# A change to a kernel

A Trainium2 kernel in raw Bass for eight cores. Each change is traced through the code before it is run; then its result is given, and at the end why.

## The inputs

From the reference program:

~~~python
kernel_name = 'mk_seq_postln_d1_jaxref_r8_ed8a14'
~~~

The reference program's inputs, by name, type and shape, before any split over the cores:

~~~text
L0_attn_hidden_states: float32 [2, 1024, 512]
L0_attn_Wq: float32 [4096, 512]
L0_attn_Wk: float32 [1024, 512]
L0_attn_Wv: float32 [1024, 512]
L0_attn_Wo: float32 [512, 4096]
L0_ffn_W_base: float32 [512, 512]
L0_ffn_b_base: float32 [512]
L0_ffn_W_router: float32 [8, 512]
L0_ffn_b_router: float32 [8]
L0_ffn_lora_A: float32 [8, 512, 16]
L0_ffn_lora_B: float32 [8, 16, 512]
~~~

## The kernel

This version passes the check below. Parts that the changes do not touch are left out, as marked.

~~~python
from contextlib import ExitStack
import concourse.bass as bass
from concourse import mybir
from concourse.alu_op_type import AluOpType as ALU
ACT = mybir.ActivationFunctionType
AX = mybir.AxisListType
F32 = mybir.dt.float32
F32R = mybir.dt.float32r
BF16 = mybir.dt.bfloat16
P = 128
N_CORES = 8
EPS = 1e-5
# ... lines 13 to 15 left out
BANK = 512
def attention_ffn(nc, xT, x, wq, wk, wv, wo, b_base, b_router, cosT, sinT, edges, inv_ranks, out):
    I, _, E = x.shape
    G = wo.shape[0]
    C = E // P
    S = cosT.shape[1]
    T = S // P
    D = P
    H = wo.shape[1] * 2
    TV = T - 1
    KEYS = TV * P
    HP = H * P
    BLOCK = 32
    BLOCKS = P // BLOCK
    NEXP = b_router.shape[0]
    R = P
    RANK = R // NEXP
    SCALE = float(D) ** -0.5
    STEPS = G * I
# ... lines 35 to 39 left out
    rope_order = list(start_rope)
    for s in range(STEPS):
        what, n = ("q", s // 2 + 1) if s % 2 == 0 else ("k", s // 2 + 2)
        if n < G:
            rope_order += [(what, n, 0), (what, n, 1)]
    rope_at = {unit: r for r, unit in enumerate(rope_order)}
    def step_rope(s, half):
        if s < 0:
            return None
        return rope_at.get(("q", s // 2 + 1, half) if s % 2 == 0 else ("k", s // 2 + 2, half))
    MOVED_STEPS = range(1, STEPS - 4)
    def has_moved(s):
        return s in MOVED_STEPS
    def moved_until(s):
        return len([j for j in MOVED_STEPS if j < s])
# ... lines 55 to 58 left out
    def is_light(s):
        return step_rope(s, 0) is None
    def step_value(s):
        return s + 4 if s + 4 < 4 * PAIRS else None
    start_splits = [("wk", 0, 0), ("wv", 0, 0), ("wq", 0, 0), ("wq", 0, 1), ("wk", 1, 0), ("wq", 1, 0), ("wq", 1, 1),
                    ("wv", 1, 0)]
    step_splits = []
    for s in range(STEPS):
        n, todo = s // 2, []
        if s == STEPS - 3:
            todo += [("wo", G - 1, 0), ("wo", G - 1, 1)]
# ... lines 70 to 76 stand in the diff
            todo.append(("wv", s // 4 + 2, 0))
        step_splits.append(todo)
    split_order = start_splits + sum(step_splits, [])
    load_at = {w: i for i, w in enumerate(split_order)}
    FIRST_SPLITS = [(("wk", 0, 0), slice(0, 1)), (("wk", 0, 0), slice(1, C)),
# ... lines 82 to 87 stand in the diff
            return ctx.enter_context(nc.sbuf_tensor(name, shape, dt))
        def sem(name):
            return ctx.enter_context(nc.semaphore(name))
        x_hi, x_lo = sb("x_hi", [P, C, S], F32R), sb("x_lo", [P, C, S], F32R)
        y = sb("y", [P, I, E])
        k_hi, k_lo = sb("k_hi", [P, 2, S], F32R), sb("k_lo", [P, 2, S], F32R)
        q_hi, q_lo = sb("q_hi", [P, H, I, P], F32R), sb("q_lo", [P, H, I, P], F32R)
# ... lines 95 to 97 left out
        oT_hi, oT_lo = sb("oT_hi", [P, HP], F32R), sb("oT_lo", [P, HP], F32R)
# ... lines 99 to 103 left out
        rope_a, rope_s = sb("rope_a", [P, 2, BANK]), sb("rope_s", [P, 2, BANK])
        cos_sb, sin_sb = sb("cos_sb", [P, S]), sb("sin_sb", [P, S])
        mask = sb("mask", [P, I, KEYS], BF16)
        ident, ident_r = sb("ident", [P, P]), sb("ident_r", [P, P], F32R)
# ... lines 108 to 120 left out
        ps_s = ctx.enter_context(nc.psum_tensor("ps_s", [P, 2, 2 * BANK], F32))
        ps_t = ctx.enter_context(nc.psum_tensor("ps_t", [P, 2, BANK], F32))
        ps_o = ctx.enter_context(nc.psum_tensor("ps_o", [P, BANK], F32))
# ... lines 124 to 131 stand in the diff
        tables_in = [sem("tables_in0"), sem("tables_in1")]
        consts_in, edges_in = sem("consts_in"), sem("edges_in")
        k_chunk_in, v_chunks_in = sem("k_chunk_in"), sem("v_chunks_in")
        cleared, warmed, built = sem("cleared"), sem("warmed"), sem("built")
        xt_in = [sem(f"xt_in{i}") for i in range(len(X_PIECES))]
        y_in = sem("y_in")
        stage_in = [sem("stage_in0"), sem("stage_in1")]
        w_hi_done, w_split = sem("w_hi_done"), sem("w_split")
# ... lines 140 to 147 stand in the diff
        inverted, normed = sem("inverted"), sem("normed")
        pT_ready, pT_hi_done, pT_split = sem("pT_ready"), sem("pT_hi_done"), sem("pT_split")
        blocks_turned, moved, pM_hi_done, pM_split = (sem("blocks_turned"), sem("moved"), sem("pM_hi_done"),
                                                      sem("pM_split"))
        o_ready, oT_hi_done, oT_split = sem("o_ready"), sem("oT_hi_done"), sem("oT_split")
        wo_ready, y_added = sem("wo_ready"), sem("y_added")
        ln1_stats, ln1_mean, ln1_std, ln1_rstd, ln1_shift, ln1_done = (
            sem("ln1_stats"), sem("ln1_mean"), sem("ln1_std"), sem("ln1_rstd"), sem("ln1_shift"), sem("ln1_done"))
        y_turned, y_hi_done, y_split = sem("y_turned"), sem("y_hi_done"), sem("y_split")
        base_summed, end_hi_done, end_split = sem("base_summed"), sem("end_hi_done"), sem("end_split")
# ... lines 158 to 168 left out
        def weight(kind, n, half):
            if kind == "wk":
                return wk_hi[:], wk_lo[:], (C, D)
            if kind == "wv":
                return wv_hi[:], wv_lo[:], (C, 2 * D)
            if kind == "wq":
                cut = slice(half * 2 * D, (half + 1) * 2 * D)
                return wq_hi[:, :, cut], wq_lo[:, :, cut], (C, 2 * D)
            cut = slice(half * 2, half * 2 + 2)
            hi, lo = wo_of(n)
            return hi[:, cut], lo[:, cut], (2, E)
        def split_done(w):
            if w in split_first:
                return first_split, len(split_first) - split_first[::-1].index(w)
            return w_split, split_on_pool.index(w) + 1
        def raw_weights(w):
            a, b = weight(*w)[2]
            return stage[load_at[w] % 2][:, 0:a * b].rearrange("p (a b) -> p a b", a=a)
        def loaded(w):
            return stage_in[load_at[w] % 2], 16 * (load_at[w] // 2 + 1)
        def own(table):
            return table.rearrange("p (t k) -> p t k", k=P)[:, 0:T:T - 1, :]
# ... lines 191 to 193 left out
        def rope_bank(r):
            return startup_bank(r) if r < 6 else ps_m[:]
# ... lines 196 to 214 left out
        def _(sp):
            def load(i):
                kind, n, half = split_order[i]
                src = {"wq": wq, "wk": wk, "wv": wv, "wo": wo}[kind]
                src = src[n, half] if kind in ("wq", "wo") else src[n]
                if i >= 2:
                    sp.wait_ge(*split_done(split_order[i - 2]))
                sp.dma_start(stage[i % 2][:, 0:src.shape[1]], src).then_inc(stage_in[i % 2], 16)
            def load_x(i):
                half, cut = X_PIECES[i][0], slice(*X_PIECES[i][1:])
                sp.dma_start(x_raw[:, half, cut], xT[half][:, cut]).then_inc(xt_in[i], 16)
            def load_tables(half):
                cut = slice(half * BANK, (half + 1) * BANK)
                sp.dma_start(cos_sb[:, cut], cosT[:, cut]).then_inc(tables_in[half], 16)
                sp.dma_start(sin_sb[:, cut], sinT[:, cut]).then_inc(tables_in[half], 16)
            def move(s):
# ... lines 231 to 237 stand in the diff
                        sp.dma_start(p_moved[to, :, rows], p_blocks[rows, :, to]).then_inc(moved, 16)
            sp.dma_start(stage[0][:, 0:D], wk[0][:, 0:D]).then_inc(k_chunk_in, 16)
            load_x(0)
            sp.dma_start(stage[0][:, D:C * D], wk[0][:, D:C * D]).then_inc(stage_in[0], 16)
            for i in range(1, 4):
                load_x(i)
            sp.dma_start(stage[1][:, 0:C * D], wv[0][:, 0:C * D]).then_inc(v_chunks_in, 16)
            sp.dma_start(stage[1][:, C * D:], wv[0][:, C * D:]).then_inc(stage_in[1], 16)
# ... lines 246 to 267 left out
            for i in range(I):
                for a, part in enumerate(PARTS[i]):
                    sp.wait_ge(*((ln2_done, i + 1), (ln2_last, 1))[a])
                    sp.dma_start(out[i][:, part], y[:, i, part]).then_inc(stored, 16)
            sp.wait_ge(stored, 16 * parts_until(I))
        @block.gpsimd
        def _(pool):
# ... lines 275 to 309 stand in the diff
                hi, lo, src = ENDS[j]
                pool.wait_ge(s_ready, (STEPS - I) * H)
                if j == 2:
                    pool.wait_ge(y_added, STEPS - 2)
                else:
                    pool.wait_ge(consts_in, 16 * 3)
                nc.gpsimd.tensor_scalar(hi, src, 1.0, 1.0, ALU.mult, ALU.mult).then_inc(end_hi_done, 1)
                pool.wait_ge(end_hi_done, j + 1)
                nc.gpsimd.tensor_tensor(lo, src, hi.bitcast(F32), ALU.subtract).then_inc(end_split, 1)
            nc.gpsimd.memset(ident[:], 0.0).then_inc(built, 1)
# ... lines 320 to 333 left out
            for i in range(I):
                for e, at in enumerate((0, KEYS - P)):
                    first = (i * 2 + e) * P
                    nc.gpsimd.tensor_scalar(mask[:, i, at:at + P], p[:, 0, 0, first:first + P], 1.0, 1.0,
                                            ALU.mult, ALU.mult).then_inc(built, 1)
            split(*split_order[5])
            for h in range(H):
                norm(0, h)
# ... lines 342 to 360 stand in the diff
        def _(pe):
            def three(out_, a_hi, a_lo, b_hi, b_lo, first, last):
                nc.tensor.matmul(out_, a_hi, b_hi, start=first, stop=False)
                nc.tensor.matmul(out_, a_hi, b_lo, start=False, stop=False)
                return nc.tensor.matmul(out_, a_lo, b_hi, start=False, stop=last)
            def project(r):
                what, n, half = rope_order[r]
                bank = rope_bank(r)
# ... lines 369 to 388 left out
            def project_v(u):
                if u:
                    pe.wait_ge(*split_done(("wv", u // 4, 0)))
                bank = value_bank(u)
# ... lines 393 to 399 left out
                mm.then_inc(v_proj, 1)
            def scores(s, h):
                n, i, u = s // I, s % I, s * H + h
                if h % 2 == 0:
                    pe.wait_ge(qk_split, rope_at[("q", n, h // 2)] + 1)
# ... lines 405 to 411 stand in the diff
                    mm = three(ps_s[:, h % 2, col * P:(col + cnt) * P], q_hi[:, h, i, :], q_lo[:, h, i, :],
                               k_hi[:, n % 2, cut], k_lo[:, n % 2, cut], True, True)
                mm.then_inc(s_ready, 1)
            def turn_p(s, t):
                k = turned_until(s) + t
# ... lines 417 to 423 stand in the diff
                    mm = nc.tensor.transpose(ps_t[:, k % 2, h * P:(h + 1) * P], p[:, s % 2, h, t * P:(t + 1) * P],
                                             ident[:])
                mm.then_inc(pT_ready, 1)
            def times_v(s, t):
                k, j, n = turned_until(s) + t, KEYS_FROM[s % I] + t, s // I
                if t == 0:
                    if s % 4 == 0:
                        pe.wait_ge(v_split, 4 * (s // 4 + 1))
                    if s == STEPS - 1:
                        pe.wait_ge(masked, STEPS * H)
                    elif s:
                        pe.wait_ge(oT_split, s)
                cut = slice(n % 2 * D, (n % 2 + 1) * D)
                v = (slice(None), n // 2 % 2, j, cut)
                of_moved = has_moved(s) and t == TV - 1
                hi, lo = (pM_hi[:], pM_lo[:]) if of_moved else (pT_hi[:, k % 2, :], pT_lo[:, k % 2, :])
                pe.wait_ge(*((pM_hi_done, moved_until(s) + 1) if of_moved else (pT_hi_done, k + 1)))
                nc.tensor.matmul(out_bank(s), v_hi[v], hi, start=t == 0, stop=False)
                nc.tensor.matmul(out_bank(s), v_lo[v], hi, start=False, stop=False)
                pe.wait_ge(*((pM_split, moved_until(s) + 1) if of_moved else (pT_split, k + 1)))
                mm = nc.tensor.matmul(out_bank(s), v_hi[v], lo, start=False, stop=t == TV - 1)
                if t == TV - 1:
# ... lines 446 to 452 stand in the diff
                pe.wait_ge(*split_done(("wo", s // I, 1)))
                w_hi, w_lo = wo_of(s // I)
                for h in range(H):
# ... lines 456 to 533 left out
            project(4)
            scores(0, 0)
            scores(0, 1)
# ... lines 537 to 545 stand in the diff
                more = s + 1 < STEPS
# ... lines 547 to 555 stand in the diff
                    scores(s + 1, 1)
                if more and s and not is_light(s):
                    times_wo(s - 1)
# ... lines 559 to 561 left out
                times_v(s, 0)
                turn_p(s, 2)
                if not more:
# ... lines 565 to 587 stand in the diff
                turn_p(s, 5)
                if s == STEPS - 1:
                    turn_y(0, 0)
# ... lines 591 to 593 left out
                if value is not None:
                    pe.wait_ge(v_split, value + 1)
# ... lines 596 to 612 left out
            base(1, range(C // 2))
            turn_gated(1)
            base(1, range(C // 2, C))
# ... lines 616 to 631 stand in the diff
                src = rope_a[:, r % 2, :]
                if what == "k":
                    if n >= 2:
                        act.wait_ge(s_ready, (n - 1) * I * H)
                    nc.scalar.copy(k_hi[:, n % 2, half * BANK:(half + 1) * BANK], src).then_inc(qk_hi_done, 1)
                else:
                    if n:
                        act.wait_ge(s_ready, (n * I - 1) * H + 2 * half + 2)
                    nc.scalar.copy(q_hi[:, 2 * half:2 * half + 2], src.rearrange("p (h a t) -> p h a t", h=2, a=I))\
                        .then_inc(qk_hi_done, 1)
            def v_high(u):
                pair, j = u // 4, u % 4
                act.wait_ge(v_proj, u + 1)
                if pair >= 2:
                    act.wait_ge(o_ready, 4 * (pair - 1))
                nc.scalar.copy(v_hi[:, pair % 2, 2 * j:2 * j + 2, :], value_bank(u).rearrange("p (t d) -> p t d", t=2))\
                    .then_inc(v_hi_done, 1)
            def exp(s, h):
                act.wait_ge(negated, s * H + h + 1)
                nc.scalar.activation(p[:, s % 2, h, :], p[:, s % 2, h, :], ACT.Exp, bias=neg_max[:, s % 2, h:h + 1],
                                     scale=SCALE, accum_out=row_sum[:, s % 2, h:h + 1]).then_inc(exp_done, 1)
            def p_high(s, t):
                k = turned_until(s) + t
                act.wait_ge(pT_ready, k + 1)
# ... lines 656 to 663 stand in the diff
            def x_high(i):
                half, cut = X_PIECES[i][0], slice(*X_PIECES[i][1:])
                act.wait_ge(xt_in[i], 16)
                nc.scalar.copy(x_hi[:, cut, half * BANK:(half + 1) * BANK], x_raw[:, half, cut]).then_inc(xh_done, 1)
            def weights_high(j):
# ... lines 669 to 674 stand in the diff
                                     scale=rstd[:, 1:2]).then_inc(ln1_last, 1)
            def std_1(i):
                act.wait_ge(ln1_mean, i + 1)
# ... lines 678 to 687 left out
            def y_high(i, a):
                act.wait_ge(y_turned, parts_until(i, a) + 1)
                nc.scalar.copy(x_hi[:, chunks_of(i, a), i * P:(i + 1) * P],
                               turned(i, a).rearrange("p (c t) -> p c t", t=P)).then_inc(y_hi_done, 1)
            def g_high(i):
                act.wait_ge(g_turned, i + 1)
                nc.scalar.copy(q_hi[:, i, 0, :], inner_bank(i)[:, 0:P]).then_inc(g_hi_done, 1)
# ... lines 695 to 697 left out
            for i in range(1, 4):
                x_high(i)
            weights_high(2)
# ... lines 701 to 719 stand in the diff
            qk_high(4)
            v_high(2)
            qk_high(5)
# ... lines 723 to 779 stand in the diff
            shifted_1()
            y_high(1, 0)
            y_high(1, 1)
# ... lines 783 to 787 left out
        def _(dve):
            def x_low(i):
                half, cut = X_PIECES[i][0], slice(*X_PIECES[i][1:])
                dst = (slice(None), cut, slice(half * BANK, (half + 1) * BANK))
# ... lines 792 to 794 left out
            def weights_low(j):
                w, cut = FIRST_SPLITS[j]
                hi, lo, _ = weight(*w)
# ... lines 798 to 831 stand in the diff
                dve.wait_ge(rope_sin, r + 1)
                nc.vector.tensor_tensor(rope_a[:, r % 2, :], rope_a[:, r % 2, :], rope_s[:, r % 2, :], ALU.add)\
                    .then_inc(rope_sum, 1)
            def qk_low(r):
                what, n, half = rope_order[r]
                dve.wait_ge(rope_sum, r + 1)
                dve.wait_ge(qk_hi_done, r + 1)
                src = rope_a[:, r % 2, :]
                if what == "k":
                    dst = (slice(None), n % 2, slice(half * BANK, (half + 1) * BANK))
                    nc.vector.tensor_tensor(k_lo[dst], src, k_hi[dst].bitcast(F32), ALU.subtract)\
                        .then_inc(qk_split, 1)
                else:
                    dst = (slice(None), slice(2 * half, 2 * half + 2))
                    nc.vector.tensor_tensor(q_lo[dst], src.rearrange("p (h a t) -> p h a t", h=2, a=I),
                                            q_hi[dst].bitcast(F32), ALU.subtract).then_inc(qk_split, 1)
            def v_low(u):
                pair, j = u // 4, u % 4
                dst = (slice(None), pair % 2, slice(2 * j, 2 * j + 2))
# ... lines 851 to 853 left out
            def mask_max(s, h):
                u, j = s * H + h, s % 2
                dve.wait_ge(s_ready, u + 1)
                nc.vector.tensor_tensor_reduce(p[:, j, h, :], ps_s[:, h % 2, 0:KEYS], mask[:, s % I, :], 1.0, MASKED,
                                               ALU.add, ALU.max, row_max[:, j, h:h + 1]).then_inc(masked, 1)
                dve.wait_ge(masked, u + 1)
                nc.vector.tensor_scalar(neg_max[:, j, h:h + 1], row_max[:, j, h:h + 1], -SCALE, None, ALU.mult)\
                    .then_inc(negated, 1)
            def invert(s, h):
                dve.wait_ge(exp_done, s * H + h + 1)
                nc.vector.reciprocal(row_inv[:, s % 2, h:h + 1], row_sum[:, s % 2, h:h + 1]).then_inc(inverted, 1)
            def p_low(s, t):
                k = turned_until(s) + t
                dve.wait_ge(pT_hi_done, k + 1)
                nc.vector.tensor_tensor(pT_lo[:, k % 2, :], ps_t[:, k % 2, :], pT_hi[:, k % 2, :].bitcast(F32),
# ... lines 869 to 876 stand in the diff
            def add_y(s):
                dve.wait_ge(wo_ready, s + 1)
                if s >= I:
                    dve.wait_ge(y_added, s - 1)
                nc.vector.tensor_tensor(y[:, s % I, :], ps_m[:], y[:, s % I, :], ALU.add).then_inc(y_added, 1)
            def stats_1(i):
                for a in range(len(PARTS[i])):
                    if i == 0:
                        dve.wait_ge(y_added, STEPS - 1)
# ... lines 886 to 962 left out
            qk_low(2)
            rope(3)
            dve.wait_ge(built, BUILT)
# ... lines 966 to 982 stand in the diff
            qk_low(5)
            v_low(3)
            dve.wait_ge(y_in, 16)
# ... lines 986 to 998 stand in the diff
                    mask_max(s + 1, 0)
                p_low(s, 1)
# ... lines 1001 to 1006 stand in the diff
                    invert(s + 1, 1)
# ... lines 1008 to 1061 stand in the diff
            gate(0)
            stats_1(1)
            g_low(0)
            normalise_1(1)
# ... lines 1066 to 1079 left out
def kernel(**inputs):
# ... lines 1081 to 1084 left out
    x, wq, wk, wv, wo = (a["L0_attn_" + k] for k in ("hidden_states", "Wq", "Wk", "Wv", "Wo"))
    B, S, E = x.shape
    D = 128
    G, C, T = wk.shape[0] // D, E // P, S // P
    I = B * S // N_CORES // P
    PER = N_CORES // B
    lora_a = a["L0_ffn_lora_A"]
    NEXP, _, RANK = lora_a.shape
# ... lines 1093 to 1097 left out
    down[NEXP * RANK:NEXP * RANK + NEXP] = a["L0_ffn_W_router"]
    exponent = (np.arange(0, D, 2, dtype=np.float32) / np.float32(D)).astype(np.float32)
    power = np.power(10000.0, exponent.astype(np.float64)).astype(np.float32)
# ... lines 1101 to 1107 stand in the diff
    from_last = np.where(col <= row, np.float32(0), np.float32(MASKED)).astype(np.float32)
    shared = {
        "wq": np.concatenate([laid(wq, G, 2), laid(a["L0_ffn_W_base"], 1, 2)], 0),
# ... lines 1111 to 1117 left out
    for core in range(N_CORES):
        b, quarter = core // PER, core % PER
        first = quarter * I * P
        order = np.roll(np.arange(S), -(first + P))
        xb = x[b]
        ins = {
# ... lines 1124 to 1127 left out
            "cosT": cosT[:, order], "sinT": sinT[:, order],
            "edges": np.concatenate([from_next if quarter < PER - 1 else clear, from_last,
                                     from_next, from_last if quarter > 0 else clear], 1),
# ... lines 1131 to 1137 stand in the diff
    out = np.empty((B, S, E), np.float32)
    for core in range(N_CORES):
        b, first = core // PER, core % PER * I * P
# ... lines 1141 to 1144 left out
~~~

## The check

Each version is built for the chip and then run in the instruction-level simulator with its race detector on. The run must end, and the outputs must be finite and agree with the reference within bounds. A version can fail by a data race, a semaphore race, a deadlock, NaN or inf, wrong values, a read of memory that it has not written, or a refusal by the build. The simulator fills memory that was never written with NaN and refuses most reads of bytes that still belong to an earlier tile.

## Change 1, to the kernel above

~~~diff
--- before.py
+++ after.py
@@ -70,7 +70,7 @@
         elif s == STEPS - 2:
             todo += [("wq", G, 0), ("wq", G, 1)]
         elif s % 2 == 0:
-            todo += [("wo", n, 0), ("wo", n, 1), ("wk", n + 2, 0)]
+            todo += [("wk", n + 2, 0), ("wo", n, 0), ("wo", n, 1)]
         elif n + 2 < G:
             todo += [("wq", n + 2, 0), ("wq", n + 2, 1)]
         if s % 4 == 3 and s // 4 + 2 <= PAIRS:
@@ -82,6 +82,7 @@
                     (("wv", 0, 0), slice(0, C // 2)), (("wv", 0, 0), slice(C // 2, C))]
     split_first = [w for w, _ in FIRST_SPLITS]
     split_on_pool = [w for w in split_order if w not in split_first]
+    high_on_act = [w for w in sum(step_splits, []) if w[:2] != ("wq", G)]
     ctx = ExitStack()
     with ctx:
         def sb(name, shape, dt=F32):
@@ -124,8 +125,9 @@
         ps_m = ctx.enter_context(nc.psum_tensor("ps_m", [P, BANK], F32))
         p_flat = p[:, :, :, :].rearrange("p a h k -> p (a h k)")
         x_raw = p_flat[:, 2 * H * KEYS - C * S:].rearrange("p (a c t) -> p a c t", a=2, c=C)
-        p_blocks, p_moved = (b[:, 1, :].rearrange("p (h k) -> p h k", h=H) for b in (rope_a, rope_s))
-        pM_hi, pM_lo = oT_hi, oT_lo
+        p_blocks, p_moved = sb("p_blocks", [P, H, P]), sb("p_moved", [P, H, P])
+        pM_hi, pM_lo = sb("pM_hi", [P, HP], F32R), sb("pM_lo", [P, HP], F32R)
+        moved_flat = p_moved[:].rearrange("p h k -> p (h k)")
         gated = rope_a
         rest_hi, rest_lo = k_hi[:, G % 2, 0:E], k_lo[:, G % 2, 0:E]
         bias_hi, bias_lo = k_hi[:, G % 2, E:2 * E], k_lo[:, G % 2, E:2 * E]
@@ -140,8 +142,7 @@
         first_hi_done, first_split = sem("first_hi_done"), sem("first_split")
         xh_done, xl_done = sem("xh_done"), sem("xl_done")
         proj_ready = sem("proj_ready")
-        rope_cos, rope_swapped, rope_sin, rope_sum = (sem("rope_cos"), sem("rope_swapped"), sem("rope_sin"),
-                                                      sem("rope_sum"))
+        rope_cos, rope_sin, rope_sum = sem("rope_cos"), sem("rope_sin"), sem("rope_sum")
         qk_hi_done, qk_split = sem("qk_hi_done"), sem("qk_split")
         v_proj, v_hi_done, v_split = sem("v_proj"), sem("v_hi_done"), sem("v_split")
         s_ready, masked, negated, exp_done = sem("s_ready"), sem("masked"), sem("negated"), sem("exp_done")
@@ -231,7 +232,6 @@
                 sp.wait_ge(blocks_turned, moved_until(s) + 1)
                 if moved_until(s):
                     sp.wait_ge(pM_split, moved_until(s))
-                sp.wait_ge(rope_sum, step_rope(s - 1, 1) + 1)
                 for a in range(BLOCKS):
                     for b in range(BLOCKS):
                         rows, to = slice(a * BLOCK, (a + 1) * BLOCK), slice(b * BLOCK, (b + 1) * BLOCK)
@@ -275,35 +275,54 @@
             def split(kind, n, half):
                 hi, lo, _ = weight(kind, n, half)
                 src = raw_weights((kind, n, half))
-                if kind == "wk" and n:
-                    pool.wait_ge(proj_ready, rope_at[("k", n - 1, 1)] + 1)
-                if kind == "wq" and n:
-                    pool.wait_ge(proj_ready, rope_at[("q", n - 1, half)] + 1)
-                if kind == "wv" and n:
-                    pool.wait_ge(v_proj, 4 * n)
-                if kind == "wo" and n == G - 1:
-                    pool.wait_ge(proj_ready, len(rope_order))
-                elif kind == "wo" and n:
-                    pool.wait_ge(wo_ready, 2 * n)
-                pool.wait_ge(*loaded((kind, n, half)))
-                if kind == "wq" and n == G:
-                    for j in range(2):
-                        diagonal = src[:, 2 * half + j, j * P:(j + 1) * P]
-                        nc.gpsimd.tensor_tensor(diagonal, diagonal, ident[:], ALU.add).then_inc(base_summed, 1)
-                    pool.wait_ge(base_summed, 2 * (half + 1))
-                nc.gpsimd.tensor_scalar(hi, src, 1.0, 1.0, ALU.mult, ALU.mult).then_inc(w_hi_done, 1)
-                pool.wait_ge(w_hi_done, split_done((kind, n, half))[1])
+                if (kind, n, half) in high_on_act:
+                    pool.wait_ge(w_hi_done, split_done((kind, n, half))[1])
+                else:
+                    if kind == "wk" and n:
+                        pool.wait_ge(proj_ready, rope_at[("k", n - 1, 1)] + 1)
+                    if kind == "wv" and n:
+                        pool.wait_ge(v_proj, 4 * n)
+                    if kind == "wq" and n:
+                        pool.wait_ge(proj_ready, rope_at[("q", n - 1, half)] + 1)
+                    pool.wait_ge(*loaded((kind, n, half)))
+                    if kind == "wq" and n == G:
+                        pool.wait_ge(base_summed, half + 1)
+                    nc.gpsimd.tensor_scalar(hi, src, 1.0, 1.0, ALU.mult, ALU.mult).then_inc(w_hi_done, 1)
+                    pool.wait_ge(w_hi_done, split_done((kind, n, half))[1])
                 a = lo.shape[1] // 2
                 nc.gpsimd.tensor_tensor(lo[:, :a], src[:, :a], hi[:, :a].bitcast(F32), ALU.subtract)
                 nc.gpsimd.tensor_tensor(lo[:, a:], src[:, a:], hi[:, a:].bitcast(F32), ALU.subtract)\
                     .then_inc(w_split, 1)
+            def add_ident(half):
+                src = raw_weights(("wq", G, half))
+                pool.wait_ge(*loaded(("wq", G, half)))
+                for j in range(2):
+                    diagonal = src[:, 2 * half + j, j * P:(j + 1) * P]
+                    ins = nc.gpsimd.tensor_tensor(diagonal, diagonal, ident[:], ALU.add)
+                ins.then_inc(base_summed, 1)
+            def rotated(r):
+                pool.wait_ge(rope_sin, r + 1)
+                nc.gpsimd.tensor_tensor(rope_a[:, r % 2, :], rope_a[:, r % 2, :], rope_s[:, r % 2, :], ALU.add)\
+                    .then_inc(rope_sum, 1)
+            def qk_low(r):
+                what, n, half = rope_order[r]
+                pool.wait_ge(qk_hi_done, r + 1)
+                src = rope_a[:, r % 2, :]
+                if what == "k":
+                    dst = (slice(None), n % 2, slice(half * BANK, (half + 1) * BANK))
+                    nc.gpsimd.tensor_tensor(k_lo[dst], src, k_hi[dst].bitcast(F32), ALU.subtract)\
+                        .then_inc(qk_split, 1)
+                else:
+                    dst = (slice(None), slice(2 * half, 2 * half + 2))
+                    nc.gpsimd.tensor_tensor(q_lo[dst], src.rearrange("p (h a t) -> p h a t", h=2, a=I),
+                                            q_hi[dst].bitcast(F32), ALU.subtract).then_inc(qk_split, 1)
             def norm(s, h):
                 pool.wait_ge(inverted, s * H + h + 1)
                 nc.gpsimd.tensor_scalar(p[:, s % 2, h, :], p[:, s % 2, h, :], row_inv[:, s % 2, h:h + 1], 1.0,
                                         ALU.mult, ALU.mult).then_inc(normed, 1)
             def moved_low(s):
                 pool.wait_ge(pM_hi_done, moved_until(s) + 1)
-                nc.gpsimd.tensor_tensor(pM_lo[:], rope_s[:, 1, :], pM_hi[:].bitcast(F32), ALU.subtract)\
+                nc.gpsimd.tensor_tensor(pM_lo[:], moved_flat, pM_hi[:].bitcast(F32), ALU.subtract)\
                     .then_inc(pM_split, 1)
             ENDS = ((bias_hi, bias_lo, bb[:]), (br_hi[:], br_lo[:], br[:]), (rest_hi, rest_lo, y[:, 1, :]))
             def split_end(j):
@@ -342,19 +361,39 @@
             split(*split_order[6])
             split(*split_order[7])
             for s in range(STEPS):
+                more = s + 1 < STEPS
+                before, first, second = step_rope(s - 1, 1), step_rope(s, 0), step_rope(s, 1)
+                late = second if step_value(s) is None else None
                 todo = list(step_splits[s])
-                for h in range(H):
-                    if s + 1 < STEPS:
-                        norm(s + 1, h)
-                    if h == H - 1 and has_moved(s):
-                        moved_low(s)
-                    if h and todo and not is_light(s):
-                        split(*todo.pop(0))
+                if before is not None and step_value(s - 1) is not None:
+                    rotated(before)
+                if before is not None:
+                    qk_low(before)
+                if todo and not is_light(s):
+                    split(*todo.pop(0))
+                if more:
+                    norm(s + 1, 0)
+                    norm(s + 1, 1)
+                if todo and not is_light(s):
+                    split(*todo.pop(0))
+                if more:
+                    norm(s + 1, 2)
+                if first is not None:
+                    rotated(first)
+                    qk_low(first)
+                if has_moved(s):
+                    moved_low(s)
+                if more:
+                    norm(s + 1, 3)
+                if late is not None:
+                    rotated(late)
                 if s == STEPS - 2:
                     split_end(0)
                     split_end(1)
+                    add_ident(0)
                     split(*todo.pop(0))
                     split_end(2)
+                    add_ident(1)
                 for w in todo:
                     split(*w)
         @block.tensor
@@ -405,7 +444,7 @@
                 if u >= 2:
                     pe.wait_ge(masked, u - 1)
                 else:
-                    pe.wait_ge(rope_cos, 3 + u)
+                    pe.wait_ge(rope_sin, 3 + u)
                     pe.wait_ge(v_split, 1 + u)
                 for col, cnt in ((0, 4), (4, 3)):
                     cut = slice((KEYS_FROM[i] + col) * P, (KEYS_FROM[i] + col + cnt) * P)
@@ -417,7 +456,7 @@
                 if t == 0:
                     pe.wait_ge(normed, (s + 1) * H)
                 if k < 2:
-                    pe.wait_ge(rope_cos, 5 + k)
+                    pe.wait_ge(rope_sin, 5 + k)
                 else:
                     pe.wait_ge(pT_split, k - 1)
                 for h in range(H):
@@ -446,7 +485,7 @@
                     mm.then_inc(o_ready, 1)
             def times_wo(s):
                 if step_rope(s, 1) is not None:
-                    pe.wait_ge(rope_cos, step_rope(s, 1) + 1)
+                    pe.wait_ge(rope_sin, step_rope(s, 1) + 1)
                 else:
                     pe.wait_ge(y_added, s)
                 pe.wait_ge(oT_hi_done, s + 1)
@@ -537,9 +576,9 @@
             project(5)
             scores(0, 2)
             scores(0, 3)
-            pe.wait_ge(rope_cos, 1)
+            pe.wait_ge(rope_sin, 1)
             project_v(2)
-            pe.wait_ge(rope_cos, 2)
+            pe.wait_ge(rope_sin, 2)
             project_v(3)
             pe.wait_ge(built, IDENT_BUILT)
             for s in range(STEPS):
@@ -547,9 +586,8 @@
                 first, value, second = step_rope(s, 0), step_value(s), step_rope(s, 1)
                 if s:
                     times_v(s - 1, TV - 2)
+                    times_v(s - 1, TV - 1)
                 turn_p(s, 0)
-                if s:
-                    times_v(s - 1, TV - 1)
                 turn_p(s, 1)
                 if more:
                     scores(s + 1, 0)
@@ -565,23 +603,23 @@
                     times_wo(s - 1)
                 if more:
                     scores(s + 1, 2)
-                times_v(s, 1)
                 if first is not None and s:
                     pe.wait_ge(y_added, s)
                     project(first)
+                times_v(s, 1)
                 turn_p(s, 3)
                 if more and is_light(s):
                     scores(s + 1, 3)
                 times_v(s, 2)
-                if more and not is_light(s):
-                    scores(s + 1, 3)
                 turn_p(s, 4)
                 if first is not None:
-                    pe.wait_ge(rope_cos, first + 1)
+                    pe.wait_ge(rope_sin, first + 1)
                     if value is not None:
                         project_v(value)
                     else:
                         project(second)
+                if more and not is_light(s):
+                    scores(s + 1, 3)
                 times_v(s, 3)
                 if more and is_light(s):
                     times_wo(s - 1)
@@ -616,16 +654,6 @@
             up(1)
         @block.scalar
         def _(act):
-            def swap(r):
-                act.wait_ge(proj_ready, r + 1)
-                if r >= 2:
-                    act.wait_ge(rope_sum, r - 1)
-                after = (r - len(start_rope)) // 2
-                if r >= len(start_rope) and r % 2 and has_moved(after):
-                    act.wait_ge(pM_split, moved_until(after) + 1)
-                bank = rope_bank(r)
-                nc.scalar.copy(rope_s[0:D // 2, r % 2, :], bank[D // 2:D, :])
-                nc.scalar.copy(rope_s[D // 2:D, r % 2, :], bank[0:D // 2, :]).then_inc(rope_swapped, 1)
             def qk_high(r):
                 what, n, half = rope_order[r]
                 act.wait_ge(rope_sum, r + 1)
@@ -656,8 +684,8 @@
                 nc.scalar.copy(pT_hi[:, k % 2, :], ps_t[:, k % 2, :]).then_inc(pT_hi_done, 1)
             def moved_high(s):
                 act.wait_ge(moved, 16 * BLOCKS * BLOCKS * (moved_until(s) + 1))
-                act.wait_ge(wo_ready, s)
-                nc.scalar.copy(pM_hi[:], rope_s[:, 1, :]).then_inc(pM_hi_done, 1)
+                act.wait_ge(o_ready, s)
+                nc.scalar.copy(pM_hi[:], moved_flat).then_inc(pM_hi_done, 1)
             def o_high(s):
                 act.wait_ge(o_ready, s + 1)
                 nc.scalar.copy(oT_hi[:], out_bank(s)).then_inc(oT_hi_done, 1)
@@ -669,6 +697,20 @@
                 w, cut = FIRST_SPLITS[j]
                 act.wait_ge(*((k_chunk_in, 16), loaded(w), (v_chunks_in, 16), loaded(w))[j])
                 nc.scalar.copy(weight(*w)[0][:, cut], raw_weights(w)[:, cut]).then_inc(first_hi_done, 1)
+            def split_high(kind, n, half):
+                hi, _, _ = weight(kind, n, half)
+                if kind == "wk":
+                    act.wait_ge(proj_ready, rope_at[("k", n - 1, 1)] + 1)
+                elif kind == "wq":
+                    act.wait_ge(proj_ready, rope_at[("q", n - 1, half)] + 1)
+                elif kind == "wv":
+                    act.wait_ge(v_proj, 4 * n)
+                elif n == G - 1:
+                    act.wait_ge(proj_ready, len(rope_order))
+                elif n:
+                    act.wait_ge(wo_ready, 2 * n)
+                act.wait_ge(*loaded((kind, n, half)))
+                nc.scalar.copy(hi, raw_weights((kind, n, half))).then_inc(w_hi_done, 1)
             def shifted_1():
                 act.wait_ge(ln1_shift, 1)
                 nc.scalar.activation(y[:, 1, PARTS[1][1]], first_sum(1, 1), ACT.Identity, bias=shift[:],
@@ -701,19 +743,13 @@
             weights_high(3)
             x_high(4)
             x_high(5)
-            swap(0)
             v_high(0)
             qk_high(0)
             v_high(1)
-            swap(1)
-            swap(2)
             qk_high(1)
-            swap(3)
             qk_high(2)
-            swap(4)
             qk_high(3)
             exp(0, 0)
-            swap(5)
             exp(0, 1)
             exp(0, 2)
             exp(0, 3)
@@ -723,57 +759,55 @@
             v_high(3)
             for s in range(STEPS):
                 more = s + 1 < STEPS
-                before, first, value, second = step_rope(s - 1, 1), step_rope(s, 0), step_value(s), step_rope(s, 1)
-                if before is not None and step_value(s - 1) is not None:
-                    swap(before)
+                before, first, value = step_rope(s - 1, 1), step_rope(s, 0), step_value(s)
+                todo = [w for w in step_splits[s] if w in high_on_act]
                 p_high(s, 0)
                 p_high(s, 1)
                 if s:
                     o_high(s - 1)
+                if todo and not is_light(s):
+                    split_high(*todo.pop(0))
                 if before is not None:
                     qk_high(before)
                 if more:
                     exp(s + 1, 0)
-                if more and s and not is_light(s):
+                if more and not is_light(s):
                     exp(s + 1, 1)
                 p_high(s, 2)
-                if s == 0:
-                    exp(s + 1, 1)
-                    swap(first)
                 if more and is_light(s):
                     exp(s + 1, 1)
-                if first is not None and s:
-                    swap(first)
+                if todo and not is_light(s):
+                    split_high(*todo.pop(0))
                 p_high(s, 3)
-                if more and s and not is_light(s):
-                    exp(s + 1, 2)
-                if s == 0:
+                if more and not is_light(s):
                     exp(s + 1, 2)
                 if s == STEPS - 1:
                     std_1(0)
                 if more and is_light(s):
                     exp(s + 1, 2)
                 p_high(s, 4)
-                if more and s:
+                if first is not None and s:
+                    qk_high(first)
+                if more and is_light(s):
                     exp(s + 1, 3)
                 if s == STEPS - 2:
                     act.wait_ge(exp_done, STEPS * H)
                     nc.scalar.activation(std2[:, 0:1], eps[:], ACT.Sqrt)
                 if value is not None:
                     v_high(value)
-                if first is not None:
+                if s == 0:
                     qk_high(first)
-                if s == 0:
-                    exp(s + 1, 3)
                 p_high(s, 5)
-                if value is None and second is not None:
-                    swap(second)
-                if s == STEPS - 1:
-                    y_high(0, 0)
                 if has_moved(s):
                     moved_high(s)
                 else:
                     p_high(s, 6)
+                if more and not is_light(s):
+                    exp(s + 1, 3)
+                for w in todo:
+                    split_high(*w)
+                if s == STEPS - 1:
+                    y_high(0, 0)
             o_high(STEPS - 1)
             g_high(0)
             std_1(1)
@@ -798,34 +832,24 @@
                 dve.wait_ge(first_hi_done, j + 1)
                 nc.vector.tensor_tensor(lo[:, cut], raw_weights(w)[:, cut], hi[:, cut].bitcast(F32), ALU.subtract)\
                     .then_inc(first_split, 1)
-            def times_cos(r):
+            def times_tables(r):
                 what, n, half = rope_order[r]
-                dve.wait_ge(rope_swapped, r + 1)
+                upper, lower = slice(0, D // 2), slice(D // 2, D)
+                dve.wait_ge(proj_ready, r + 1)
                 if r >= 2:
                     dve.wait_ge(qk_split, r - 1)
                 if what == "k":
-                    nc.vector.tensor_tensor(rope_a[:, r % 2, :], rope_bank(r), cos_sb[:, half * BANK:(half + 1) * BANK],
-                                            ALU.mult).then_inc(rope_cos, 1)
+                    to_cos, to_sin, bank = rope_a[:, r % 2, :], rope_s[:, r % 2, :], rope_bank(r)
+                    cos, sin = (table[:, half * BANK:(half + 1) * BANK] for table in (cos_sb, sin_sb))
                 else:
-                    heads = "p (h a t) -> p h a t"
-                    nc.vector.tensor_tensor(rope_a[:, r % 2, :].rearrange(heads, h=2, a=I),
-                                            rope_bank(r).rearrange(heads, h=2, a=I),
-                                            own(cos_sb[:]).unsqueeze(1).broadcast_to([P, 2, I, P]), ALU.mult)\
-                        .then_inc(rope_cos, 1)
-            def times_sin(r):
-                what, n, half = rope_order[r]
-                dve.wait_ge(rope_swapped, r + 1)
-                if what == "k":
-                    s = rope_s[:, r % 2, :]
-                    nc.vector.tensor_tensor(s, s, sin_sb[:, half * BANK:(half + 1) * BANK], ALU.mult)\
-                        .then_inc(rope_sin, 1)
-                else:
-                    s = rope_s[:, r % 2, :].rearrange("p (h a t) -> p h a t", h=2, a=I)
-                    sn = own(sin_sb[:]).unsqueeze(1).broadcast_to([P, 2, I, P])
-                    nc.vector.tensor_tensor(s, s, sn, ALU.mult).then_inc(rope_sin, 1)
+                    to_cos, to_sin, bank = (b.rearrange("p (h a t) -> p h a t", h=2, a=I)
+                                            for b in (rope_a[:, r % 2, :], rope_s[:, r % 2, :], rope_bank(r)))
+                    cos, sin = (own(table[:]).unsqueeze(1).broadcast_to([P, 2, I, P]) for table in (cos_sb, sin_sb))
+                nc.vector.tensor_tensor(to_cos, bank, cos, ALU.mult).then_inc(rope_cos, 1)
+                nc.vector.tensor_tensor(to_sin[upper], bank[lower], sin[lower], ALU.mult)
+                nc.vector.tensor_tensor(to_sin[lower], bank[upper], sin[upper], ALU.mult).then_inc(rope_sin, 1)
             def rope(r):
-                times_cos(r)
-                times_sin(r)
+                times_tables(r)
                 rotated(r)
             def rotated(r):
                 dve.wait_ge(rope_cos, r + 1)
@@ -869,8 +893,8 @@
                                         ALU.subtract).then_inc(pT_split, 1)
             def turn_blocks(s):
                 dve.wait_ge(normed, (s + 1) * H)
-                dve.wait_ge(qk_split, step_rope(s - 1, 1) + 1)
-                nc.vector.transpose(p_blocks, p[:, s % 2, :, KEYS - P:]).then_inc(blocks_turned, 1)
+                dve.wait_ge(moved, 16 * BLOCKS * BLOCKS * moved_until(s))
+                nc.vector.transpose(p_blocks[:], p[:, s % 2, :, KEYS - P:]).then_inc(blocks_turned, 1)
             def o_low(s):
                 dve.wait_ge(oT_hi_done, s + 1)
                 nc.vector.tensor_tensor(oT_lo[:], out_bank(s), oT_hi[:].bitcast(F32), ALU.subtract).then_inc(oT_split, 1)
@@ -966,17 +990,15 @@
             mask_max(0, 0)
             qk_low(3)
             mask_max(0, 1)
-            times_cos(4)
+            times_tables(4)
             invert(0, 0)
             mask_max(0, 2)
             invert(0, 1)
             mask_max(0, 3)
-            times_cos(5)
             invert(0, 2)
-            times_sin(4)
+            rotated(4)
             invert(0, 3)
-            rotated(4)
-            times_sin(5)
+            times_tables(5)
             qk_low(4)
             rotated(5)
             v_low(2)
@@ -986,13 +1008,13 @@
             for s in range(STEPS):
                 more = s + 1 < STEPS
                 before, first, value, second = step_rope(s - 1, 1), step_rope(s, 0), step_value(s), step_rope(s, 1)
-                if before is not None and step_value(s - 1) is not None:
-                    rope(before)
+                late = second if value is None else None
+                before = None if s and step_value(s - 1) is None else before
+                if before is not None:
+                    times_tables(before)
                 p_low(s, 0)
                 if s:
                     o_low(s - 1)
-                if before is not None:
-                    qk_low(before)
                 if has_moved(s):
                     turn_blocks(s)
                 if more:
@@ -1001,6 +1023,8 @@
                 if more:
                     mask_max(s + 1, 1)
                     invert(s + 1, 0)
+                if s == 0:
+                    times_tables(first)
                 if more and s and not is_light(s):
                     add_y(s - 1)
                 if more and s and not is_light(s):
@@ -1008,54 +1032,41 @@
                 p_low(s, 2)
                 if s == 0:
                     invert(s + 1, 1)
-                    times_cos(first)
                 if not more:
                     add_y(s - 1)
                     stats_1(0)
-                if more and s:
+                if more:
                     mask_max(s + 1, 2)
-                    if first is not None:
-                        times_cos(first)
-                    else:
+                    if first is None:
                         invert(s + 1, 1)
+                if first is not None and s:
+                    times_tables(first)
                 p_low(s, 3)
-                if more and s and not is_light(s):
-                    invert(s + 1, 2)
-                if s == 0:
-                    mask_max(s + 1, 2)
-                    times_sin(first)
-                    rotated(first)
+                if more and not is_light(s):
                     invert(s + 1, 2)
                 if s == STEPS - 1:
                     normalise_1(0)
-                if more:
+                if more and is_light(s):
                     mask_max(s + 1, 3)
+                    invert(s + 1, 2)
+                p_low(s, 4)
                 if more and is_light(s):
-                    invert(s + 1, 2)
-                if first is not None and s:
-                    times_sin(first)
-                    rotated(first)
-                p_low(s, 4)
-                if more and s:
                     invert(s + 1, 3)
                 if value is not None:
                     v_low(value)
-                if first is not None:
-                    qk_low(first)
-                if s == 0:
-                    invert(s + 1, 3)
+                if more and not is_light(s):
+                    mask_max(s + 1, 3)
                 if more and is_light(s):
                     add_y(s - 1)
                 p_low(s, 5)
+                if more and not is_light(s):
+                    invert(s + 1, 3)
                 if s == STEPS - 1:
                     y_low(0, 0)
-                if value is None and second is not None:
-                    times_cos(second)
                 if not has_moved(s):
                     p_low(s, 6)
-                if value is None and second is not None:
-                    times_sin(second)
-                    rotated(second)
+                if late is not None:
+                    times_tables(late)
             o_low(STEPS - 1)
             dve.wait_ge(consts_in, 16 * 3)
             sparsemax(0)
@@ -1101,7 +1112,7 @@
     inverse = (np.float32(1.0) / power).astype(np.float32)
     angle = (np.arange(S, dtype=np.float32)[None, :] * inverse[:, None]).astype(np.float64)
     cos, sin = np.cos(angle).astype(np.float32), np.sin(angle).astype(np.float32)
-    cosT, sinT = np.concatenate([cos, cos], 0), np.concatenate([-sin, sin], 0)
+    cosT, sinT = np.concatenate([cos, cos], 0), np.concatenate([sin, -sin], 0)
     row, col = np.arange(P)[:, None], np.arange(P)[None, :]
     clear = np.zeros((P, P), np.float32)
     from_next = np.where(col >= row, np.float32(0), np.float32(MASKED)).astype(np.float32)
@@ -1131,7 +1142,7 @@
             "inv_ranks": np.float32(1) / np.arange(1, NEXP + 1, dtype=np.float32),
         }
         cores.append({k: np.ascontiguousarray(v) for k, v in ins.items()})
-    nc = bacc.Bacc("TRN2", target_bir_lowering=False, num_devices=1)
+    nc = bacc.Bacc("TRN2", target_bir_lowering=False, num_devices=1, dynamic_dma_scratch_size=1024)
     program(nc, cores[0], (I, P, E))
     r = run_bass_kernel_spmd(nc, [{f"in_{k}": v for k, v in ins.items()} for ins in cores],
                              core_ids=list(range(N_CORES)))
~~~

### Trace

1. Hunks in order.
   - `wk` moves ahead of `wo` in even steps' split lists.
   - `high_on_act` is added.
   - `p_blocks`, `p_moved`, `pM_hi` and `pM_lo` get their own SBUF.
   - `rope_swapped` goes, and `move` loses its `rope_sum` wait.
   - Pool `split` is divided: ACT's `split_high` writes the high halves and increments `w_hi_done`. `add_ident`, `rotated` and `qk_low` are added on Pool.
   - The Pool step loop is reordered.
   - PE waits change from `rope_cos` to `rope_sin`, with reorders of `times_v`, `scores` and `project`.
   - ACT loses `swap`; `moved_high` waits `o_ready`.
   - DVE gets `times_tables`; `turn_blocks` waits `moved`; its loop is reordered.
   - `sinT` signs flip, and the DMA scratch becomes 1024.

2. Space. With H=4 and P=128, each new buffer is 512 fp32 = 2 KiB, so 8 KiB in all. The Trainium skill's SBUF page puts the default DMA scratch at 16 KiB per partition, so 1024 bytes returns about 15 KiB. Net use falls. The printed DMAs go out on SP, which needs no software ring.

3. Rope arithmetic. Formerly `rope_s[0:64] = bank[64:128]` was multiplied by `-sin`. Now `to_sin[upper] = bank[lower] * sin[lower]`, and the lower half of the new table is `-sin`. The other half gives `bank[upper] * sin`. Values agree. Each instruction has one PSUM input and one SBUF input, both from the same start partition, so both are legal for VectorE.

4. Does dropping the `rope_cos` wait on Pool expose `rope_a`? `rotated(r)` waits `rope_sin >= r+1`, incremented by a DVE instruction behind the cosine product in the same strict FIFO. For reuse, `times_tables(r)` waits `qk_split >= r-1`, meaning unit r-2 is split, hence rotated and copied. Closed.

5. `rope_sum` and `qk_split` now have two incrementing engines. DVE supplies units 0 to 5. Pool's first is unit 6, behind `rope_sin >= 7`. DVE issues `times_tables(6)` in step 0, behind `rotated(5)` and `qk_low(5)`. Pool's `qk_low(6)` follows `qk_hi_done >= 7`, which follows `rope_sum >= 7`. The handover is ordered.

6. Moved block. `moved_high(s)` waits `o_ready >= s`, so `times_v(s-1, 6)` has read the old `pM_hi`. `moved_low` waits `pM_hi_done`. The DMA into `p_moved` waits `pM_split` of the earlier move, and `turn_blocks` waits for all earlier DMA increments before rewriting `p_blocks`. At s=1 both counts are 0 and nothing is live. Closed.

7. Deadlock in a middle step, s=6. ACT does `p_high` 0 and 1, `o_high(5)`, `split_high(wk,5)`, `qk_high(before)`. Pool does `rotated(before)` first, so `qk_high` is served; DVE issued its tables at the top of the step. `split_high(wo,3,0)` waits `wo_ready >= 6`, which `times_wo(5)` supplies before PE's `turn_p(6,2)`, with no need of that ACT item. `exp(7,3)` follows `moved_high`; Pool reaches `moved_low(6)` before `norm(7,3)`. No cycle in printed lines. In the last roped steps `rotated(late)` waits for DVE's final `times_tables(late)`, which needs `exp(s+1,3)` but nothing later from Pool. At STEPS-2 Pool does `add_ident(0)` before splitting half 0, then `add_ident(1)`; the thresholds 1 and 2 fit.

8. `w_hi_done`. `split_on_pool` drops `wk 0` and `wv 0`, leaving start splits `wq00, wq01, wk1, wq10, wq11, wv1` with thresholds 1 to 6. All six are Pool's: `tensor_scalar(...).then_inc(w_hi_done, 1)` then `pool.wait_ge(w_hi_done, k)`. The next, `wk 2`, has threshold 7 and is raised by ACT.

9. Can ACT's first increment arrive before Pool's sixth? After `norm(0, h)` Pool runs `split(*split_order[6])` (threshold 5) and `split(*split_order[7])` (threshold 6). ACT in step 0 runs `p_high(0,0)`, `p_high(0,1)`, then `split_high("wk",2,0)`, as step 0 is not light. What it waits for:
   - `pT_ready >= 2`, from `turn_p`, which needs `normed >= 4`. Those norms precede split 6 on Pool.
   - `proj_ready >= rope_at[("k",1,1)]+1`, a startup projection.
   - `loaded`: `wk 2` is load 8, and `load(8)` waits `split_done(split_order[6])`, that is `w_split >= 5`.
   Nothing printed requires split 7's high copy. Part of SP's issue list is left out, but `load` itself asks only for the split two places back.

10. By hand: after split 6, `w_hi_done = 5` and `w_split = 5`. Load 8 fills `stage[0]`, disjoint from `stage[1]` where `wv 1` sits. ACT copies and raises `w_hi_done` to 6. Pool's high copy for `wv 1` may still be in flight, and its `wait_ge(w_hi_done, 6)` is met by ACT's increment. The subtraction could then read `wv_hi` unfinished. In usual timing the DMA's roughly 2 µs keeps ACT late, but that is duration, not an edge. Does another edge close it? `w_split >= 6` gates load 9, which is `wo 0 0`, not load 8. `qk_high(5)` and `v_high(3)` concern DVE and PE. None closes it.

11. Later handovers. From `wk 2` on, Pool waits for ACT's increments in the same list order, so thresholds match. Before `wq G` Pool has waited for every ACT high half, and ACT raises no more. Only the first handover is open. The former code had Pool as the sole incrementer of `w_hi_done`, so this is new.

12. Weighing. Arithmetic, space, the moved block and the rope handover hold, and no deadlock shows. The unordered pair on `w_hi_done` at threshold 6 is present in the dependency structure whatever the simulated timing, so the race detector is expected to meet it as a wait that two different increments can satisfy. A data race on `wv_hi` is its consequence, behind the semaphore fault. The forecast is a semaphore race.

Verdict before the run: it fails with a semaphore race (chance of passing: 23 in 100).

### Result

The version failed with a semaphore race.

~~~text
SemaphoreRace: Activation (I-3916) increments semaphore 118:w_hi_done from 6 to 7 and is not ordered after Pool (I-426)'s wait for it >= 6, which can be met by Pool (I-424) (incremented it to 6) and also by this update: on hardware the wait may pass after either.
~~~

## Trying a fix

Steps 9 to 11 found it. `w_hi_done` 5 to 6 is Pool's I-424 for `wv 1`, awaited by I-426; Activation's I-3916, the first `split_high`, nominally 6 to 7, lacks an edge behind either. The repair makes each `split_high` wait for the preceding count, which orders that handover.

~~~diff
--- before.py
+++ after.py
@@ -711,4 +711,5 @@
                     act.wait_ge(wo_ready, 2 * n)
                 act.wait_ge(*loaded((kind, n, half)))
+                act.wait_ge(w_hi_done, split_done((kind, n, half))[1] - 1)
                 nc.scalar.copy(hi, raw_weights((kind, n, half))).then_inc(w_hi_done, 1)
             def shifted_1():
~~~

For `wk 2` the new wait asks for 6, reachable only through Pool's six increments, so the increment to 7 follows all that Pool's wait counted. Pool's `wv 1` split needs `v_proj` 4, already required by `v_high(3)`, and nothing from Activation's step loop, so no cycle appears. Later waits ask only for Activation's own earlier increments. The remaining risk is a fault later in the reordered steps, hidden by this early stop; the printed handovers look closed. Chance of passing: 77 in 100.

The patched version passed the check.

The pass confirms that the handover on `w_hi_done` is ordered and that no later fault stops this version in the simulator; it was not run on a chip. The patch cures the fault. It gives up one overlap: ACT's copy for `wk 2`, and the work behind it, now waits for Pool's high copy of `wv 1`. The later waits ask only for ACT's own preceding increments. A semaphore of its own for ACT's high halves is another possible mend that would not need this wait.

## Why change 1 failed

Where every increment adds 1, as on `w_hi_done`, an increment that a `wait_ge` did not count is safe only when it is ordered after that wait, or after the increments that the wait counted. The message applies this rule. Before change 1, Pool alone raised `w_hi_done` and waited on it in its own order, so the case could not arise.

Harm on a chip is not shown. If ACT's increment arrived first, the wait would no longer hold Pool's subtraction until the high copy of `wv_hi` is complete. The Trainium skill's GPSIMD page describes stale reads of partitions that a different core wrote in the preceding Pool instruction. Here the copy and the subtraction start at the same partition, so each core reads what it wrote itself, and that hazard does not arise between these two instructions. Not run on a chip.

The trace in hindsight. The forecast was right. Step 10 decided it, with steps 8 and 9 supplying the threshold of 6 and the load gate at `w_split` 5.

Step 10's "raises `w_hi_done` to 6" is the early-ACT order; the message shows the recorded order, 6 to 7. These agree. The unfinished read in step 10 and the data race on `wv_hi` that step 12 calls its consequence were not shown: the run stopped at the semaphore race.

Step 2's "returns about 15 KiB" rests on the builder honouring the argument; the build did reach the simulator.

Step 5 called the `rope_sum` and `qk_split` handover ordered, and step 7 found no cycle among printed lines. The failing run stopped at the first race and settled neither. The patched version leaves those lines as they were and passed, so the check finds no fault in either. Step 9 leaned partly on SP's unprinted issue list.

To carry over. When part of a semaphore's increments moves to another engine, check at the handover that the new engine's first increment is ordered after the old engine's last wait, or after the increments which that wait counts, not merely that the thresholds add up.
